# A change to a kernel

A Trainium2 kernel in raw Bass. Each change is traced through the code before it is run; then its result is given, and at the end why.

## The inputs

From the reference program:

~~~python
kernel_name = 'mk_recurrent_d1_jaxref_r4_699e76'
~~~

The reference program's inputs, by name, type and shape:

~~~text
L0_attn_x: float32 [4, 512, 512]
L0_attn_wq: float32 [2048, 512]
L0_attn_wk: float32 [512, 512]
L0_attn_wv: float32 [512, 512]
L0_attn_wo: float32 [512, 2048]
L0_ffn_gate_w: float32 [512, 1536]
L0_ffn_up_w: float32 [512, 1536]
L0_ffn_down_w: float32 [1536, 512]
L0_ffn_gate_scale: float32 [1536]
L0_ffn_up_scale: float32 [1536]
L0_ffn_down_scale: float32 [512]
~~~

## The kernel

This version passes the check below. Parts that the changes do not touch are left out, as marked.

~~~python
from contextlib import ExitStack
import concourse.bass as bass
from concourse import mybir
F32 = mybir.dt.float32
F32R = mybir.dt.float32r
I32 = mybir.dt.int32
ALU = mybir.AluOpType
ACT = mybir.ActivationFunctionType
P = 128
NB, S, D = 4, 512, 512
H, HKV, DH = 16, 4, 128
FF = 1536
EPS = 1e-5
KT = D // P
TT = S // P
MT = FF // P
NG = HKV
HG = H // HKV
PT = 1 + HG
ROT = DH // 2
HALF = S // 2
BLOCKS = [(2, 0, 2, 2, 2), (2, 2, 2, 2, 2), (3, 0, HG, 3, 1), (0, 0, HG, 1, 1), (1, 0, HG, 1, 1), (0, 0, HG, 0, 1)]
NBL = len(BLOCKS)
OTILES = [(slice(0, 2), slice(HALF, S)), (slice(2, 4), slice(HALF, S)),
          (slice(0, HG), slice(P, 2 * P)), (slice(0, HG), slice(0, P))]
ODONE = [2, 2, 4, 5]
OF_BLOCK = [0, 1, None, 2, 2, 3]
NOT = len(OTILES)
LAG = 3
VD = HALF // P
QD = HG // 2
SC = QD
NEL = SC + NBL
SRING = 5
HEAD = 3
RRING = 3
FLAG = 2
FRING = 3
PARTS = 3
XRING = 6
ORDER = [1, 2, 3, 0]
LGROUPS = [(0, 2), (2, 4), (4, 8), (8, 12), (12, 16)]
SLABS = 2
WRING = 3
WHOLE = PARTS * KT * P
GU = 2 * KT * P
PIECES = ([(m, c * KT * P, (c + 1) * KT * P) for c0, c1 in ((0, 2), (2, PARTS)) for m in range(SLABS) for c in range(c0, c1)]
          + [(m, 0, WHOLE) for m in range(SLABS, MT)])
NPIECES = len(PIECES)
UNITS = [(s, m) for m in range(MT) for s in (0, 1)] + [(s, m) for s in (2, 3) for m in range(MT)]
NU = len(UNITS)
UNIT = {sm: u for u, sm in enumerate(UNITS)}
TRING = 3
QK = 1 + HG
VT_AT = {(2, m): 2 * TT + m for m in range(TT)} | {(3, m): 3 * TT + m for m in range(TT)}
NV = NB * TT
VSLOT = 2
VFIRST = 4
SPILL = 4
LND = 4
DECAY_JOBS = [(2, 0), (2, 1), (0, 0), (0, 1), (1, 0), (1, 1), (3, 0), (3, 1)]
REFETCH = {2: 0, 3: 1, 4: 0, 5: 1}
VD_AT = {}
for x, t in enumerate((1, 3, 5, 7, 9, 11, 13, 15)):
    for half in range(2):
        VD_AT[2 + (t + half) // MT, (t + half) % MT] = (x, half)
AW_FROM = 6
EXP_MASK = 0x7F800000
F8_SCALE = 1.5 * 2.0**20
F8_FLOOR = 1.5 * 2.0**14
def attention_mlp_kernel(nc, x_nat, x_t, attn_w, wv_tab, out_w, mlp_w, scales, rope_tab, decay_tab, q_decay_tab,
                         k_decay_tab, ident_in, out):
    ctx = ExitStack()
    with ctx:
        sem = lambda name: ctx.enter_context(nc.semaphore(name))
        def sb(name, shape, dt=F32, scope=ctx):
            return scope.enter_context(nc.sbuf_tensor(name, shape, dt))
        v_dram = nc.dram_tensor("v_split", (NB, NG, P, 2, TT, DH), F32, kind="Internal").ap()
        vd_dram = nc.dram_tensor("v_decayed", (NB, NG, P, VD, 2, S), F32, kind="Internal").ap()
        xn_dram = nc.dram_tensor("xn_split", (NB, P, 2, KT, S), F32, kind="Internal").ap()
        g_dram = nc.dram_tensor("mlp_gate", (KT, P, NB * S), F32, kind="Internal").ap()
# ... lines 82 to 125 left out
        rot1 = sb("rot1", [P, RRING, S])
# ... lines 127 to 138 left out
        ow = sb("ow", [P, 2, HG, D], F32R)
        o_r = sb("o_r", [P, 2, HG, S], F32R)
        acc = sb("acc", [P, NB, KT, S])
        fin = stage_all[:].rearrange("p (u t) s -> p u t s", t=2)
        bank = [ctx.enter_context(nc.psum_tensor(f"bank{i}", [P, 512], F32)) for i in range(8)]
# ... lines 144 to 146 left out
        o_ps = [bank[3], bank[6], bank[7], bank[3]]
        inter_ps = o_ps[0:2]
        proj_ps = [bank[4], bank[5], bank[0], bank[1], bank[2]]
        out_ps = [bank[4], bank[6], bank[5], bank[4]]
        def st_bank(n):
            return bank[7] if is_first(n) else bank[3]
        tail_ps = [[bank[5], bank[0], bank[4], bank[1]], [bank[2], bank[6], bank[7], bank[5]]]
        TAIL = [(half, u) for half in (1, 0) for u in range(KT)]
        def tail_in(u):
            return tail_sb[:, :, u, :]
        def proj_bank(n, tile):
            return ([bank[4], bank[5], bank[6], bank[4], bank[5]] if is_first(n) else proj_ps)[tile]
        kt_ps = bank[7]
        def v_bank(v):
            return bank[4 + v] if v < TT else bank[v - TT] if v < 2 * TT else bank[7]
        def v_slot(v):
            return v_first[v % VFIRST // 2][:, v % 2] if v < 2 * TT else vs[:, v % VSLOT]
        def v_ring(v):
            return (v % VFIRST, v // VFIRST) if v < 2 * TT else (VFIRST + v % VSLOT, (v - 2 * TT) // VSLOT)
        def xn_of(s):
            return xn12[:, s - 1] if s in (1, 2) else xn0[:]
# ... lines 168 to 173 left out
        fin_ld = [sem(f"fin_ld{u}") for u in range(KT)]
        stored = [sem(f"stored{u}") for u in range(KT)]
        tail_ld = [sem(f"tail_ld{u}") for u in range(KT)]; tail_stored = sem("tail_stored")
# ... lines 177 to 195 left out
        fin_p = sem("fin_p"); fin_d = sem("fin_d")
        tail_out = sem("tail_out"); tail_acc = sem("tail_acc"); tail_p = sem("tail_p"); tail_d = sem("tail_d")
        block = ctx.enter_context(nc.Block())
        def ln_ps(i):
            return bank[i % TT] if i < 2 * TT else bank[7]
        def ready(m, down=False):
            if m < SLABS:
                return 2 * SLABS + m + 1 if down else 2 * m + 2
            return PARTS * SLABS + 2 * (m - SLABS) + (2 if down else 1)
        def slot(e):
            return (e + VD) % SRING
        def prior(n, e):
            return n * NEL + (e - SRING + 1 if e >= SRING else e + SRING - NEL + 1 if e < NEL - SRING else e - NEL + 1)
        def run_steps(eng, step):
            def group(g, final):
                step(g * NB, g, 0, start=True, final=final)
                with eng.Fori(1, NB - 1) as b:
                    step(b + g * NB, g, b, final=final)
                step(g * NB + (NB - 1), g, NB - 1, edge=not final, final=final, last=final)
            group(0, False)
            with eng.Fori(1, NG - 1) as g:
                group(g, False)
            group(NG - 1, True)
        @block.sync
        def _(sp):
            def load_x(i):
                if i >= XRING:
                    sp.wait_ge(ln_t, i - XRING + 1)
                sp.dma_start(stage[:, i % XRING, :], x_nat[ORDER[i // TT], :, i % TT, :]).then_inc(x_in[i % XRING], 16)
            def load_piece(q):
                m, c0, c1 = PIECES[q]
                sp.dma_start(wst[:, m, c0:c1], mlp_w[m, :, c0:c1]).then_inc(w_first[q], 16)
            def load_w(m):
                if m >= WRING:
                    sp.wait_ge(w_ready, ready(m - WRING, down=True))
                sp.dma_start(wst[:, m % WRING, :], mlp_w[m]).then_inc(w_in[m % WRING], 16)
            def spill_xn(s):
                sp.wait_ge(ln_lo, TT * (s + 1))
                sp.dma_start(xn_dram[ORDER[s]], xn_of(s).bitcast(F32)).then_inc(xn_out0 if s == 0 else xn_out, 16)
            def spill_last(i):
                a, k = i // 2, i % 2 * 2
                sp.wait_ge(ln_lo, NB * TT)
                sp.dma_start(xn_dram[ORDER[NB - 1], :, a, k:k + 2, :], xn0[:, a, k:k + 2, :].bitcast(F32)).then_inc(xn_out, 16)
            def store_gates(s):
                for d in range(KT):
                    sp.wait_ge(gate_d, s * KT + d + 1)
                    sp.dma_start(g_dram[d, :, bass.ts(ORDER[s], S)], gout[:, d, :]).then_inc(gate_out, 16)
            def load_decay(g):
                sp.dma_start(decay[:], decay_tab[g]).then_inc(decay_in, 16)
                sp.dma_start(q_decay[:], q_decay_tab[g]).then_inc(decay_in, 16)
            def load_aw(g):
                sp.dma_start(stage[:, 0:PT, :], attn_w[g]).then_inc(aw_in, 16)
            def store_v(v):
                s, j = divmod(v, TT)
                sp.wait_ge(v_lo, v + 1)
                for part in range(2):
                    sp.dma_start(v_dram[ORDER[s], :, :, part, j, :].rearrange("g p e -> p g e"),
                                 v_slot(v)[:, part]).then_inc(v_out[v_ring(v)[0]], 16)
            def fetch_v(x):
                s, j = DECAY_JOBS[x]
                r = REFETCH[x]
                if x == 2:
                    for i in range(VFIRST):
                        sp.wait_ge(v_out[i], 32 * (2 * TT // VFIRST))
                sp.wait_ge(v_out[VFIRST + r], 32 * (TT // VSLOT))
                if x >= 4:
                    sp.wait_ge(raw_d, x - 1)
                for part in range(2):
                    sp.dma_start(vs[:, r, part], v_dram[ORDER[s], :, :, part, j, :].rearrange("g p e -> p g e")).then_inc(v_back[r], 16)
            def store_vd(x, half):
                s, j = DECAY_JOBS[x]
                for g in (2 * half, 2 * half + 1):
                    y = NG * x + g
                    sp.wait_ge(vd_lo, y + 1)
                    sp.dma_start(vd_dram[ORDER[s], g, :, j], vd_split[:, y % 2].bitcast(F32)).then_inc(vd_out[y % 2], 16)
# ... lines 271 to 327 left out
            def load_v(b, g):
                sp.dma_start(v_r[:].bitcast(F32), v_dram[b, g]).then_inc(v_in, 16)
            def load_vd(b, g):
                sp.dma_start(vd_r[:].bitcast(F32), vd_dram[b, g]).then_inc(vd_in, 16)
# ... lines 332 to 335 left out
            def load_xn(n, b):
                sp.wait_ge(proj_d, n * PT + PT)
                sp.dma_start(xn0[:].bitcast(F32), xn_dram[b]).then_inc(xn_in, 16)
            def load_fin(b, u):
                if b >= 1:
                    sp.wait_ge(stored[u], 16 * b)
                sp.dma_start(fin[:, u, 0, :], x_t[u, :, bass.ts(b, S)]).then_inc(fin_ld[u], 16)
                sp.dma_start(fin[:, u, 1, :], g_dram[u, :, bass.ts(b, S)]).then_inc(fin_ld[u], 16)
            def store_fin(b, u):
                sp.wait_ge(fin_d, b * KT + u + 1)
                sp.dma_start(out[u, :, bass.ts(b, S)], fin[:, u, 0, :]).then_inc(stored[u], 16)
            def group(g, final):
                for b in range(NB):
# ... lines 349 to 369 left out
                        load_v((b + 1) % NB, g + (b + 1) // NB)
                    if final and b < NB - 1:
                        store_fin(b, 0)
                    if not (final and b >= NB - 2):
                        load_xn(n + 1, (b + 2) % NB)
                    if final and b < NB - 1:
                        if b == NB - 2:
                            load_tail(0)
                        for u in range(1, KT):
                            store_fin(b, u)
                            if b < NB - 2:
                                load_fin(b + 1, u - 1)
                            else:
                                load_tail(u)
                        if b < NB - 2:
                            load_fin(b + 1, KT - 1)
            def load_tail(u):
                tokens = slice((NB - 1) * S, NB * S)
                if u == 0:
                    sp.wait_ge(proj_d, NG * NB * PT)
                sp.dma_start(tail_in(u)[:, 0, :], x_t[u, :, tokens]).then_inc(tail_ld[u], 16)
                sp.dma_start(tail_in(u)[:, 1, :], g_dram[u, :, tokens]).then_inc(tail_ld[u], 16)
            def last_stores():
                for k, (half, u) in enumerate(TAIL):
                    sp.wait_ge(tail_d, k + 1)
                    sp.dma_start(out[u, :, bass.ts((NB - 1) * 2 + half, HALF)],
                                 tail_in(u)[:, 0, bass.ts(half, HALF)]).then_inc(tail_stored, 16)
            load_xn(0, 1)
            store_gates(3)
            with sp.Fori(0, NG - 1) as g:
                group(g, False)
            group(NG - 1, True)
            last_stores()
            for u in range(KT):
                sp.wait_ge(stored[u], 16 * (NB - 1))
            sp.wait_ge(tail_stored, 16 * len(TAIL))
        @block.scalar
        def _(act):
            def norm(i):
                act.wait_ge(rstd_d, i // TT + 2)
                act.activation(stage[:, i % XRING, :], stage[:, i % XRING, :], ACT.Identity,
                               bias=nmr[:, i:i + 1], scale=rstd[:, i:i + 1]).then_inc(normed, 1)
            def norm_hi(i):
                s, j = divmod(i, TT)
                act.wait_ge(ln_t, i + 1)
                if i == 3 * TT:
                    act.wait_ge(xn_out0, 16)
                act.copy(xn_of(s)[:, 0, :, bass.ts(j, P)],
                         ln_ps(i)[:].rearrange("p (k c) -> p k c", k=KT)).then_inc(ln_hi, 1)
            def w_floor(q):
                m, c0, c1 = PIECES[q]
                act.wait_ge(k_exp, q + 1)
                act.activation(mag[:, c0:c1], mag[:, c0:c1], ACT.Relu, bias=floor_b[:],
                               scale=F8_SCALE).then_inc(k_made, 1)
            def silu_gate(s, m):
                u = UNIT[s, m]
                act.wait_ge(gu_done, 2 * u + 1)
                if s == 0 and m >= 2:
                    act.wait_ge(f_lo, m - 1)
                elif s >= 2:
                    act.wait_ge(f_lo, (s - 1) * MT + m + 1)
                if s == 1 and m in (KT, KT + 2):
                    act.wait_ge(v_out[2 + (m - KT) // 2], 32 * (2 * TT // VFIRST))
                dst = fz0[:, m % 2, :] if s == 0 else f_all[:, m, :]
                act.activation(dst, gu_ps[(2 * u) % 3][:], ACT.Silu, scale=scale_sb[:, m:m + 1]).then_inc(silu_d, 1)
            def fuse_hi(e):
                s, m = divmod(e, MT)
                act.wait_ge(f_d, UNIT[s, m] + 1)
                if e >= FRING:
                    act.wait_ge(down_d, e - FRING + 1)
                src = fz0[:, m % 2, :] if s == 0 else f_all[:, m, :]
                act.copy(fsplit[:, e % FRING, 0, :], src).then_inc(f_hi, 1)
            def gates(s):
                act.wait_ge(down_d, s * MT + MT)
                if s >= 1:
                    act.wait_ge(gate_out, s * (16 * KT))
                for d in range(KT):
                    act.activation(gout[:, d, :], down_ps[d][:], ACT.Silu,
                                   scale=scale_sb[:, 2 * MT + d:2 * MT + d + 1]).then_inc(gate_d, 1)
            def aw_split_hi(g, t):
                act.wait_ge(aw_in, g * 16 + 16)
                act.copy(aw[:, 0, t, :, :], stage[:, t, :]).then_inc(aw_hi, 1)
            def wv_split_hi(k):
                act.wait_ge(wv_in[k], 16)
                act.copy(wv[:, 0, k, :], wv_raw[:, k, :]).then_inc(wv_hi, 1)
# ... lines 455 to 466 left out
            def vd_round(x, half):
                for g in (2 * half, 2 * half + 1):
                    y = NG * x + g
                    act.wait_ge(vd_m, y + 1)
                    if y >= 2:
                        act.wait_ge(vd_out[y % 2], 16 * (y // 2))
                    act.copy(vd_split[:, y % 2, 0, :], vd_sb[:, y % 2, :]).then_inc(vd_hi, 1)
# ... lines 474 to 539 left out
            def ow_split_hi(g, h):
                act.wait_ge(ow_in, g * 16 + 16)
                if h == 0:
                    act.wait_ge(out_d, g * (NB * KT) + KT)
                act.copy(ow[:, 0, h, :], stage[:, h, :]).then_inc(ow_hi, 1)
            def qk_round(n, r):
                first = is_first(n)
                act.wait_ge(qk_sum, n * QK + r + 1)
                if not first:
                    act.wait_ge(score_d, n * NBL)
                dst = k_r[:, 0, :] if r == 0 else q_r[:, 0, r - 1, :]
                act.copy(dst, rot1[:, r % RRING, :]).then_inc(qk_hi, 1)
            def turn(n, r):
                first = is_first(n)
                ps = proj_bank(n, r)
                act.wait_ge(proj_d, n * PT + r + 1)
                if r >= RRING:
                    act.wait_ge(qk_sum, n * QK + r - RRING + 1)
                elif r == 0 and not first:
                    act.wait_ge(qk_sum, n * QK)
                act.copy(rot2[0:ROT, r % RRING, :], ps[ROT:, :])
                act.copy(rot2[ROT:, r % RRING, :], ps[0:ROT, :]).then_inc(turned, 1)
            def kn_round(n):
                act.wait_ge(kt_d, n + 1)
                act.copy(kn_r[:, 0, :, :], kt_ps[:, 0:HALF].rearrange("p (t e) -> p t e", t=VD)).then_inc(kn_hi, 1)
            def st_round(n):
                act.wait_ge(state_d, n + 1)
                act.copy(st_r[:, 0, :, :], st_bank(n)[:].rearrange("p (h e) -> p h e", h=HG)).then_inc(st_hi, 1)
            def decayed_round(n, e):
                if e < SC:
                    act.wait_ge(q_decayed, n * HG + 2 * e + 2)
                else:
                    act.wait_ge(decayed, n * NBL + e - SC + 1)
                if e >= SRING:
                    act.wait_ge(d_used, prior(n, e))
                else:
                    if_later(n, lambda: act.wait_ge(d_used, prior(n, e)))
                act.copy(d_r[:, slot(e), 0, :], d_sb[:, slot(e), :]).then_inc(d_hi, 1)
            def projections(n, beside={}):
                for other in beside.get(0, ()):
                    other()
                for r in range(1, QK):
                    for other in beside.get(r, ()):
                        other()
                    turn(n, r)
                    qk_round(n, r - 1)
                    for other in beside.get(-r, ()):
                        other()
                    if r == 2:
                        kn_round(n)
                for other in beside.get(QK, ()):
                    other()
                decayed_round(n, 0)
                qk_round(n, QK - 1)
                decayed_round(n, 1)
                for other in beside.get("state", ()):
                    other()
                st_round(n)
            def o_round(n, i):
                act.wait_ge(d_used, n * NEL + SC + ODONE[i] + 1)
                if i == 0:
                    act.wait_ge(out_d, n * KT + KT)
                hs, qs = OTILES[i]
                act.copy(o_r[:, 0, hs, qs], o_ps[i][:].rearrange("p (h c) -> p h c", h=hs.stop - hs.start)).then_inc(o_hi, 1)
            def step(n, g, b, start=False, edge=False, final=False, last=False):
                for t in range(HEAD, NBL):
                    decayed_round(n, SC + t)
                    if edge and t == HEAD:
                        aw_split_hi(g + 1, 0)
                for i in range(2):
                    o_round(n, i)
                if edge:
                    aw_split_hi(g + 1, 1)
                elif not last:
                    turn(n + 1, 0)
                for i in range(2, NOT):
                    o_round(n, i)
                if edge:
                    aw_split_hi(g + 1, 2)
                    turn(n + 1, 0)
                if last:
                    return
                beside = {}
                if edge:
                    beside = {r: [lambda t=t: aw_split_hi(g + 1, t) for t in ts] for r, ts in ((0, (3, 4)),)}
                if start:
                    beside = {r: [lambda h=h: ow_split_hi(g, h) for h in hs] for r, hs in ((0, (0, 1, 2)), (1, (3,)))}
                projections(n + 1, beside)
                for t in range(HEAD):
                    decayed_round(n + 1, SC + t)
            first = (NB - 1) * MT
            gates(NB - 2)
            fuse_hi(first + 1)
            turn(0, 0)
            fuse_hi(first + 2)
            projections(0, {1: [lambda: fuse_hi(first + 3)], -1: [lambda: fuse_hi(first + 4)],
                            2: [lambda: fuse_hi(first + 5)],
                            3: [lambda: fuse_hi(first + 6), lambda: fuse_hi(first + 7)],
                            4: [lambda: fuse_hi(first + 8), lambda: fuse_hi(first + 9)],
                            QK: [lambda: fuse_hi(first + 10), lambda: fuse_hi(first + 11)],
                            "state": [lambda: gates(NB - 1)]})
            for t in range(HEAD):
                decayed_round(0, SC + t)
            run_steps(act, step)
        @block.vector
        def _(dve):
            def tile_stats(i):
                dve.wait_ge(x_in[i % XRING], 16 * (i // XRING + 1))
                dve.bn_stats(stats[:, i, :], stage[:, i % XRING, :]).then_inc(stats_d, 1)
            def mean_var(grp):
                i0, i1 = LGROUPS[grp]
                dve.wait_ge(stats_d, i1)
                for i in range(i0, i1):
                    dve.bn_aggr(mv[:, i, :], stats[:, i, :]).then_inc(aggr_d, 1)
                dve.wait_ge(aggr_d, i1)
                dve.tensor_scalar(rs[:, 0, i0:i1], mv[:, i0:i1, 1], EPS, None, ALU.add).then_inc(var_d, 1)
            def inv_std(grp):
                i0, i1 = LGROUPS[grp]
                c = 3 * grp
                guess = rs[:, 1, i0:i1]
                dve.wait_ge(pow_d, grp + 1)
                dve.tensor_tensor(rs[:, 2, i0:i1], guess, rs[:, 0, i0:i1], ALU.mult).then_inc(newton, 1)
                dve.wait_ge(newton, c + 1)
                dve.scalar_tensor_tensor(out=rs[:, 3, i0:i1], in0=rs[:, 2, i0:i1], scalar=-0.5, in1=guess,
                                         op0=ALU.mult, op1=ALU.mult).then_inc(newton, 1)
                dve.wait_ge(newton, c + 2)
                dve.scalar_tensor_tensor(out=rstd[:, i0:i1], in0=rs[:, 3, i0:i1], scalar=1.5, in1=guess,
                                         op0=ALU.add, op1=ALU.mult).then_inc(newton, 1)
                dve.wait_ge(newton, c + 3)
                dve.scalar_tensor_tensor(out=nmr[:, i0:i1], in0=mv[:, i0:i1, 0], scalar=-1.0, in1=rstd[:, i0:i1],
                                         op0=ALU.mult, op1=ALU.mult).then_inc(rstd_d, 1)
            def norm(i):
                dve.wait_ge(rstd_d, 1 if i < LGROUPS[0][1] else 2)
                dve.tensor_scalar(stage[:, i % XRING, :], stage[:, i % XRING, :], rstd[:, i:i + 1], nmr[:, i:i + 1],
                                  ALU.mult, ALU.add).then_inc(normed, 1)
            def norm_lo(i):
                s, j = divmod(i, TT)
                dve.wait_ge(ln_hi, i + 1)
                hi, lo = (xn_of(s)[:, part, :, bass.ts(j, P)] for part in range(2))
                dve.tensor_tensor(lo, ln_ps(i)[:].rearrange("p (k c) -> p k c", k=KT), hi.bitcast(F32),
                                  ALU.subtract).then_inc(ln_lo, 1)
# ... lines 681 to 706 left out
            def fuse(s, m):
                u = UNIT[s, m]
                f = fz0[:, m % 2, :] if s == 0 else f_all[:, m, :]
                dve.wait_ge(gu_done, 2 * u + 2)
                dve.wait_ge(silu_d, u + 1)
                dve.scalar_tensor_tensor(out=f, in0=gu_ps[(2 * u + 1) % 3][:], scalar=scale_sb[:, MT + m:MT + m + 1],
                                         in1=f, op0=ALU.mult, op1=ALU.mult).then_inc(f_d, 1)
            def wv_split_lo(k):
                dve.wait_ge(wv_hi, k + 1)
                dve.tensor_tensor(wv[:, 1, k, :], wv_raw[:, k, :], wv[:, 0, k, :].bitcast(F32), ALU.subtract).then_inc(wv_lo, 1)
            def v_rest(v):
                dve.wait_ge(v_hi, v + 1)
                dve.tensor_tensor(v_slot(v)[:, 1].bitcast(F32R), v_bank(v)[:].rearrange("p (g e) -> p g e", g=NG),
                                  v_slot(v)[:, 0], ALU.subtract).then_inc(v_lo, 1)
# ... lines 721 to 736 left out
            def vd_rest(x, half):
                for g in (2 * half, 2 * half + 1):
                    y = NG * x + g
                    dve.wait_ge(vd_hi, y + 1)
                    dve.tensor_tensor(vd_split[:, y % 2, 1, :], vd_sb[:, y % 2, :], vd_split[:, y % 2, 0, :].bitcast(F32),
                                      ALU.subtract).then_inc(vd_lo, 1)
            def aw_split_lo(g, t):
                dve.wait_ge(aw_hi, g * PT + t + 1)
                dve.tensor_tensor(aw[:, 1, t, :, :],
                                  stage[:, t, :].rearrange("p (k c) -> p k c", k=KT),
                                  aw[:, 0, t, :, :].bitcast(F32), ALU.subtract).then_inc(aw_lo, 1)
# ... lines 748 to 834 left out
            def ow_split_lo(g, h):
                dve.wait_ge(ow_hi, g * HG + h + 1)
                dve.tensor_tensor(ow[:, 1, h, :], stage[:, h, :], ow[:, 0, h, :].bitcast(F32),
                                  ALU.subtract).then_inc(ow_lo, 1)
            dve.wait_ge(rope_in, 16)
            def rotate(n, r):
                first = is_first(n)
                dve.wait_ge(turned, n * QK + r + 1)
                if r >= RRING:
                    dve.wait_ge(qk_lo, n * QK + r - RRING + 1)
                    if r == RRING:
                        dve.wait_ge(kt_d, n + 1)
                    else:
                        dve.wait_ge(q_decayed, n * HG + r - RRING)
                elif r == 0 and not first:
                    dve.wait_ge(qk_lo, n * QK)
                    dve.wait_ge(q_decayed, n * HG)
                dve.tensor_tensor(rot1[:, r % RRING, :], proj_bank(n, r)[:], rope[:, 0, :], ALU.mult)
                dve.tensor_tensor(rot2[:, r % RRING, :], rot2[:, r % RRING, :], rope[:, 1, :],
                                  ALU.mult).then_inc(rot_d, 1)
            def qk_rest(n, r):
                dve.wait_ge(qk_hi, n * QK + r + 1)
                dst, hi = (k_r[:, 1, :], k_r[:, 0, :]) if r == 0 else (q_r[:, 1, r - 1, :], q_r[:, 0, r - 1, :])
                dve.tensor_tensor(dst, rot1[:, r % RRING, :], hi.bitcast(F32), ALU.subtract).then_inc(qk_lo, 1)
            def q_decay_head(n, h):
                e = h // 2
                if h % 2 == 0:
                    if_later(n, lambda: dve.wait_ge(d_lo, prior(n, e)))
                dve.tensor_tensor(d_sb[:, slot(e), bass.ts(h % 2, HALF)], rot1[:, (h + 1) % RRING, HALF:S],
                                  q_decay[:, h, :], ALU.mult).then_inc(q_decayed, 1)
            def kn_rest(n):
                dve.wait_ge(kn_hi, n + 1)
                dve.tensor_tensor(kn_r[:, 1, :, :], kt_ps[:, 0:HALF].rearrange("p (t e) -> p t e", t=VD),
                                  kn_r[:, 0, :, :].bitcast(F32), ALU.subtract).then_inc(kn_lo, 1)
            def st_rest(n):
                dve.wait_ge(st_hi, n + 1)
                dve.tensor_tensor(st_r[:, 1, :, :], st_bank(n)[:].rearrange("p (h e) -> p h e", h=HG),
                                  st_r[:, 0, :, :].bitcast(F32), ALU.subtract).then_inc(st_lo, 1)
            def projections(n, g, tables=None, beside={}, after={}):
                for other in beside.get(0, ()):
                    other()
                for r in range(1, QK):
                    for other in beside.get(r, ()):
                        other()
                    rotate(n, r)
                    qk_rest(n, r - 1)
                    if r == 2:
                        kn_rest(n)
                    if r == 2 and tables is not None:
                        dve.wait_ge(decay_in, tables * 32 + 32)
                    if r >= 2:
                        q_decay_head(n, r - 2)
                    for other in after.get(r, ()):
                        other()
                qk_rest(n, QK - 1)
                q_decay_head(n, HG - 1)
            def decay_block(n, t):
                j, h0, nh, i0, ni = BLOCKS[t]
                e = SC + t
                dve.wait_ge(score_d, n * NBL + t + 1)
                if e >= SRING:
                    dve.wait_ge(d_lo, prior(n, e))
                else:
                    if_later(n, lambda: dve.wait_ge(d_lo, prior(n, e)))
                by_head = lambda ap: ap.rearrange("p (h i c) -> p h i c", h=nh, i=ni)
                dve.tensor_tensor(by_head(d_sb[:, slot(e), :]), by_head(sc_ps[t % TRING][:]),
                                  decay[:, h0:h0 + nh, i0 - j:i0 - j + ni, :], ALU.mult).then_inc(decayed, 1)
            def o_rest(n, i):
                dve.wait_ge(o_hi, n * NOT + i + 1)
                hs, qs = OTILES[i]
                dve.tensor_tensor(o_r[:, 1, hs, qs], o_ps[i][:].rearrange("p (h c) -> p h c", h=hs.stop - hs.start),
                                  o_r[:, 0, hs, qs].bitcast(F32), ALU.subtract).then_inc(o_lo, 1)
            def accumulate(n, g, b, u):
                dve.wait_ge(out_d, n * KT + KT + u + 1)
                if is_first(g):
                    dve.tensor_copy(acc[:, b, u, :], out_ps[u][:]).then_inc(acc_d, 1)
                    return
                dve.tensor_tensor(acc[:, b, u, :], out_ps[u][:], acc[:, b, u, :], ALU.add).then_inc(acc_d, 1)
            def finish(n, b, u):
                dve.wait_ge(acc_d, n * KT + KT + u + 1)
                dve.wait_ge(fin_ld[u], b * 32 + 32)
                dve.tensor_tensor(fin[:, u, 1, :], acc[:, b, u, :], fin[:, u, 1, :], ALU.mult).then_inc(fin_p, 1)
                dve.wait_ge(fin_p, b * KT + u + 1)
                dve.tensor_tensor(fin[:, u, 0, :], fin[:, u, 1, :], fin[:, u, 0, :], ALU.add).then_inc(fin_d, 1)
            def tail_piece(k):
                half, u = TAIL[k]
                b, cols = NB - 1, bass.ts(half, HALF)
                x, gate = tail_in(u)[:, 0, cols], tail_in(u)[:, 1, cols]
                dve.wait_ge(tail_out, k + 1)
                dve.tensor_tensor(acc[:, b, u, cols], tail_ps[k // KT][u][:, 0:HALF], acc[:, b, u, cols],
                                  ALU.add).then_inc(tail_acc, 1)
                dve.wait_ge(tail_ld[u], 32)
                dve.wait_ge(tail_acc, k + 1)
                dve.tensor_tensor(gate, acc[:, b, u, cols], gate, ALU.mult).then_inc(tail_p, 1)
                dve.wait_ge(tail_p, k + 1)
                dve.tensor_tensor(x, gate, x, ALU.add).then_inc(tail_d, 1)
            def step(n, g, b, start=False, edge=False, final=False, last=False):
                def collect(u):
                    accumulate(n, g, b, u)
                    if final and u < KT - 1:
                        finish(n, b, u)
                for t in range(HEAD, NBL):
                    decay_block(n, t)
                    if edge and t == HEAD:
                        aw_split_lo(g + 1, 0)
                for i in range(2):
                    o_rest(n, i)
                if edge:
                    aw_split_lo(g + 1, 1)
                elif not last:
                    rotate(n + 1, 0)
                for i in range(2, NOT):
                    o_rest(n, i)
                if final and not start:
                    finish(n - 1, b - 1, KT - 1)
                if edge:
                    aw_split_lo(g + 1, 2)
                    rotate(n + 1, 0)
                if not last:
                    beside = {}
                    if edge:
                        beside = {r: [lambda t=t: aw_split_lo(g + 1, t) for t in ts] for r, ts in ((0, (3, 4)),)}
                    if start:
                        beside = {r: [lambda h=h: ow_split_lo(g, h) for h in hs] for r, hs in ((0, (0, 1, 2)), (1, (3,)))}
                    after = {r: [lambda u=r - 2: collect(u)] for r in (2, 3, 4)}
                    projections(n + 1, g + 1 if edge else g, g + 1 if edge else None, beside, after)
                if last:
                    for k in range(len(TAIL)):
                        tail_piece(k)
                    return
                st_rest(n + 1)
                for t in range(HEAD):
                    decay_block(n + 1, t)
                collect(KT - 1)
            rotate(0, 0)
            projections(0, 0, 0)
            st_rest(0)
            for t in range(HEAD):
# ... lines 973 to 977 left out
        def _(pool):
            pool.memset(floor_b[:], -F8_FLOOR).then_inc(floor_c, 1)
            pool.memset(minus_half[:], -0.5).then_inc(pow_c, 1)
            pool.wait_ge(pow_c, 1)
            def power(grp):
                i0, i1 = LGROUPS[grp]
                pool.wait_ge(var_d, grp + 1)
                pool.tensor_tensor(rs[:, 1, i0:i1], rs[:, 0, i0:i1], minus_half[:, 0:i1 - i0], ALU.pow).then_inc(pow_d, 1)
            def fuse_rest(e):
                s, m = divmod(e, MT)
                src = fz0[:, m % 2, :] if s == 0 else f_all[:, m, :]
                pool.wait_ge(f_hi, e + 1)
                pool.tensor_tensor(fsplit[:, e % FRING, 1, :], src, fsplit[:, e % FRING, 0, :].bitcast(F32),
                                   ALU.subtract).then_inc(f_lo, 1)
# ... lines 992 to 1004 left out
            def decayed_rest(n, e):
                pool.wait_ge(d_hi, n * NEL + e + 1)
                pool.tensor_tensor(d_r[:, slot(e), 1, :], d_sb[:, slot(e), :],
                                   d_r[:, slot(e), 0, :].bitcast(F32), ALU.subtract).then_inc(d_lo, 1)
            def projections(n, beside={}):
                for r in range(QK):
                    for other in beside.get(r, ()):
                        other()
                    pool.wait_ge(rot_d, n * QK + r + 1)
                    pool.tensor_tensor(rot1[:, r % RRING, :], rot1[:, r % RRING, :], rot2[:, r % RRING, :],
                                       ALU.add).then_inc(qk_sum, 1)
                for other in beside.get(QK, ()):
                    other()
                for e in range(SC):
                    decayed_rest(n, e)
            def step(n, g, b, start=False, edge=False, final=False, last=False):
                for t in range(HEAD, NBL):
                    decayed_rest(n, SC + t)
                if last:
                    return
                projections(n + 1)
                for t in range(HEAD):
                    decayed_rest(n + 1, SC + t)
            first = (NB - 1) * MT
            fuse_rest(first + 1)
            projections(0, {1: [lambda: fuse_rest(first + 2), lambda: fuse_rest(first + 3)],
# ... lines 1031 to 1038 left out
        def _(pe):
            def products(dst, pairs, start=True, stop=True):
                for x, (a, b) in enumerate(pairs):
                    last = pe.matmul(dst, a, b, start=start and x == 0, stop=stop and x == len(pairs) - 1)
                return last
            SPLIT = [(0, 0), (0, 1), (1, 0)]
            def v_part(v, parts):
                s, j = divmod(v, TT)
                for x in parts:
                    a, c = SPLIT[x]
                    last = products(v_bank(v)[:], [(xn_of(s)[:, a, k, bass.ts(j, P)], wv[:, c, k, :]) for k in range(KT)],
                                    start=x == 0, stop=x == len(SPLIT) - 1)
                return last
            def v_first_high(v):
                pe.wait_ge(ln_hi, v + 1)
                if v == 0:
                    pe.wait_ge(wv_hi, KT)
                v_part(v, (0,))
            def v_first_rest(v):
                if v == 0:
                    pe.wait_ge(wv_lo, KT)
                pe.wait_ge(ln_lo, v + 1)
                v_part(v, (1, 2)).then_inc(v_d, 1)
            def v_tile(v):
                if v < 2 * TT:
                    pe.wait_ge(ln_lo, v + 1)
                elif v in (2 * TT, 3 * TT):
                    pe.wait_ge(ln_lo, v + TT)
                else:
                    pe.wait_ge(v_lo, v)
                v_part(v, range(len(SPLIT))).then_inc(v_d, 1)
            def ln_transpose(i):
                pe.wait_ge(normed, i + 1)
# ... lines 1072 to 1080 left out
            def free_bank(q):
                if q >= 3:
                    pe.wait_ge(f_d if (q - 3) % 2 else silu_d, (q - 3) // 2 + 1)
                else:
                    pe.wait_ge(v_lo, q + 1)
            def gate_up_half(u, side, part):
                s, m = UNITS[u]
                return products(gu_ps[(2 * u + side) % 3][:], [(gu_w[:, m, side, k, :], xn_of(s)[:, part, k, :]) for k in range(KT)],
                                start=(part == 0), stop=(part == 1))
# ... lines 1090 to 1168 left out
            def transpose_k(n):
                pe.wait_ge(qk_sum, n * QK + 1)
                if not is_first(n):
                    pe.wait_ge(o_lo, (n - 1) * NOT + 3)
                else:
                    pe.wait_ge(v_lo, NV)
                for j in range(VD):
                    last = pe.transpose(kt_ps[:, bass.ts(j, P)], rot1[:, 0, bass.ts(j, P)], ident[:])
                last.then_inc(kt_d, 1)
            def state(n):
                pe.wait_ge(kn_lo, n + 1)
                if_later(n, lambda: pe.wait_ge(o_lo, n * NOT))
                pe.wait_ge(vd_in, n * 16 + 16)
                for j in range(VD):
                    last = products(st_bank(n)[:], [(kn_r[:, a, j, :], vd_r[:, j, c, :]) for a, c in SPLIT],
                                    start=(j == 0), stop=(j == VD - 1))
                last.then_inc(state_d, 1)
            def inter(n):
                pe.wait_ge(st_lo, n + 1)
                if is_first(n):
                    pe.wait_ge(gate_d, NB * KT)
                else:
                    pe.wait_ge(acc_d, n * KT + 2)
                for x in range(QD):
                    pe.wait_ge(d_lo, n * NEL + x + 1)
                    tile = inter_ps[x][:].rearrange("p (h c) -> p h c", h=2)
                    for h in range(2):
                        last = products(tile[:, h, :], [(st_r[:, a, 2 * x + h, :], d_r[:, slot(x), c, bass.ts(h, HALF)])
                                                        for a, c in SPLIT], start=(h == 0), stop=False)
                    last.then_inc(d_used, 1)
            def projections(n, g_edge=None, skip_first=1, beside={}):
                for tile in range(skip_first, PT):
                    project(n, tile, g_edge)
                    if tile == 2:
                        transpose_k(n)
                    for other in beside.get(tile, ()):
                        other()
            def scores(n, t):
                j, h0, nh, i0, ni = BLOCKS[t]
                if t >= TRING:
                    pe.wait_ge(decayed, n * NBL + t - TRING + 1)
                else:
                    pe.wait_ge(qk_lo, n * QK + 1 + h0 + nh)
                    if is_first(n):
                        pe.wait_ge(gate_d, (NB - 1) * KT + t + 1)
                products(sc_ps[t % TRING][:], [(k_r[:, a, bass.ts(j, P)], q_r[:, c, h0:h0 + nh, i0 * P:(i0 + ni) * P])
                                               for a, c in SPLIT]).then_inc(score_d, 1)
            def times_v(n, t):
                j, h0, nh, i0, ni = BLOCKS[t]
# ... lines 1218 to 1221 left out
                if t == NBL - 1:
                    pe.wait_ge(o_lo, n * NOT + 1)
                pe.wait_ge(d_lo, n * NEL + e + 1)
                if OF_BLOCK[t] is None:
# ... lines 1226 to 1228 left out
                    last.then_inc(d_used, 1)
                else:
                    x = OF_BLOCK[t]
                    products(o_ps[x][:], pairs(slice(0, S)), start=t in (3, 5), stop=t in ODONE).then_inc(d_used, 1)
            def last_out_projection(n):
                pe.wait_ge(acc_d, n * KT + KT)
                for k, (half, u) in enumerate(TAIL):
                    if u == 0:
                        pe.wait_ge(o_lo, n * NOT + (NOT if half == 0 else 2))
                    if k == len(TAIL) - 1:
                        pe.wait_ge(tail_acc, 1)
                    products(tail_ps[k // KT][u][:, 0:HALF], [(ow[:, a, h, bass.ts(u, P)], o_r[:, c, h, bass.ts(half, HALF)])
                                                              for h in range(HG) for a, c in SPLIT]).then_inc(tail_out, 1)
            def out_projection(n, g, u):
                if u == 0:
                    pe.wait_ge(rot_d, n * QK + QK + 1)
                elif u == 2:
                    pe.wait_ge(rot_d, n * QK + QK + 2)
                elif u == KT - 1:
                    pe.wait_ge(acc_d, n * KT + KT + 1)
                products(out_ps[u][:], [(ow[:, a, h, bass.ts(u, P)], o_r[:, c, h, :])
                                        for h in range(HG) for a, c in SPLIT]).then_inc(out_d, 1)
            def step(n, g, b, start=False, edge=False, final=False, last=False):
                g_edge = g + 1 if edge else None
                for t in range(HEAD, NBL + LAG):
                    if t < NBL:
                        scores(n, t)
                    if t == NBL and not last:
                        project(n + 1, 0, g_edge)
                    if t >= LAG:
                        times_v(n, t - LAG)
                if last:
                    last_out_projection(n)
                    return
                def first_out():
                    pe.wait_ge(o_lo, n * NOT + NOT)
                    if start:
                        pe.wait_ge(ow_lo, g * HG + HG)
                    out_projection(n, g, 0)
                projections(n + 1, g_edge, beside={2: [first_out], 3: [lambda: out_projection(n, g, 1)],
                                                   4: [lambda: out_projection(n, g, 2)]})
                state(n + 1)
                out_projection(n, g, KT - 1)
                for t in range(HEAD):
                    scores(n + 1, t)
                inter(n + 1)
            first = (NB - 1) * MT
            project(0, 0, 0)
            down(first)
            project(0, 1, 0)
# ... lines 1279 to 1295 left out
def is_first(n):
    return isinstance(n, int) and n == 0
def if_later(n, wait):
    if not is_first(n):
        wait()
# ... lines 1301 to 1316 left out
    return rope, c(decay), c(q_decay), c(k_decay), np.eye(P, dtype=f)
def kernel(L0_attn_x, L0_attn_wq, L0_attn_wk, L0_attn_wv, L0_attn_wo, L0_ffn_gate_w, L0_ffn_up_w, L0_ffn_down_w,
# ... lines 1319 to 1340 left out
    args = [nc.dram_tensor(f"in_{k}", a.shape, F32, kind="ExternalInput").ap() for k, a in arrays.items()]
    out = nc.dram_tensor("out_t", (KT, P, NB * S), F32, kind="ExternalOutput").ap()
# ... lines 1343 to 1347 left out
~~~

## The check

Each version is built for the chip and then run in the instruction-level simulator with its race detector on. The run must end, and the outputs must be finite and agree with the reference within bounds. A version can fail by a data race, a semaphore race, a deadlock, NaN or inf, wrong values, a read of memory that it has not written, or a refusal by the build. The simulator fills memory that was never written with NaN and refuses most reads of bytes that still belong to an earlier tile.

## Change 1, to the kernel above

~~~diff
--- before.py
+++ after.py
@@ -150,8 +150,8 @@
         out_ps = [bank[4], bank[6], bank[5], bank[4]]
         def st_bank(n):
             return bank[7] if is_first(n) else bank[3]
-        tail_ps = [[bank[5], bank[0], bank[4], bank[1]], [bank[2], bank[6], bank[7], bank[5]]]
-        TAIL = [(half, u) for half in (1, 0) for u in range(KT)]
+        tail_ps = [bank[5], bank[0], bank[4], bank[1], bank[2], bank[6]]
+        TAIL = [(0, slice(HALF, S)), (1, slice(HALF, S)), (2, slice(0, S)), (3, slice(0, S)), (0, slice(0, HALF)), (1, slice(0, HALF))]
         def tail_in(u):
             return tail_sb[:, :, u, :]
         def proj_bank(n, tile):
@@ -373,16 +373,16 @@
                     if not (final and b >= NB - 2):
                         load_xn(n + 1, (b + 2) % NB)
                     if final and b < NB - 1:
-                        if b == NB - 2:
-                            load_tail(0)
-                        for u in range(1, KT):
-                            store_fin(b, u)
-                            if b < NB - 2:
+                        store_fin(b, 1)
+                        if b < NB - 2:
+                            load_fin(b + 1, 0)
+                            for u in range(2, KT):
+                                store_fin(b, u)
                                 load_fin(b + 1, u - 1)
-                            else:
+                            load_fin(b + 1, KT - 1)
+                        else:
+                            for u in range(KT):
                                 load_tail(u)
-                        if b < NB - 2:
-                            load_fin(b + 1, KT - 1)
             def load_tail(u):
                 tokens = slice((NB - 1) * S, NB * S)
                 if u == 0:
@@ -390,10 +390,12 @@
                 sp.dma_start(tail_in(u)[:, 0, :], x_t[u, :, tokens]).then_inc(tail_ld[u], 16)
                 sp.dma_start(tail_in(u)[:, 1, :], g_dram[u, :, tokens]).then_inc(tail_ld[u], 16)
             def last_stores():
-                for k, (half, u) in enumerate(TAIL):
+                for k, (u, cols) in enumerate(TAIL):
+                    if k in (2, 3):
+                        store_fin(NB - 2, k)
                     sp.wait_ge(tail_d, k + 1)
-                    sp.dma_start(out[u, :, bass.ts((NB - 1) * 2 + half, HALF)],
-                                 tail_in(u)[:, 0, bass.ts(half, HALF)]).then_inc(tail_stored, 16)
+                    sp.dma_start(out[u, :, (NB - 1) * S + cols.start:(NB - 1) * S + cols.stop],
+                                 tail_in(u)[:, 0, cols]).then_inc(tail_stored, 16)
             load_xn(0, 1)
             store_gates(3)
             with sp.Fori(0, NG - 1) as g:
@@ -595,6 +597,7 @@
                 for other in beside.get("state", ()):
                     other()
                 st_round(n)
+                decayed_round(n, SC)
             def o_round(n, i):
                 act.wait_ge(d_used, n * NEL + SC + ODONE[i] + 1)
                 if i == 0:
@@ -625,7 +628,7 @@
                 if start:
                     beside = {r: [lambda h=h: ow_split_hi(g, h) for h in hs] for r, hs in ((0, (0, 1, 2)), (1, (3,)))}
                 projections(n + 1, beside)
-                for t in range(HEAD):
+                for t in range(1, HEAD):
                     decayed_round(n + 1, SC + t)
             first = (NB - 1) * MT
             gates(NB - 2)
@@ -638,7 +641,7 @@
                             4: [lambda: fuse_hi(first + 8), lambda: fuse_hi(first + 9)],
                             QK: [lambda: fuse_hi(first + 10), lambda: fuse_hi(first + 11)],
                             "state": [lambda: gates(NB - 1)]})
-            for t in range(HEAD):
+            for t in range(1, HEAD):
                 decayed_round(0, SC + t)
             run_steps(act, step)
         @block.vector
@@ -886,8 +889,9 @@
                         q_decay_head(n, r - 2)
                     for other in after.get(r, ()):
                         other()
+                dve.wait_ge(qk_sum, n * QK + QK)
+                q_decay_head(n, HG - 1)
                 qk_rest(n, QK - 1)
-                q_decay_head(n, HG - 1)
             def decay_block(n, t):
                 j, h0, nh, i0, ni = BLOCKS[t]
                 e = SC + t
@@ -917,11 +921,11 @@
                 dve.wait_ge(fin_p, b * KT + u + 1)
                 dve.tensor_tensor(fin[:, u, 0, :], fin[:, u, 1, :], fin[:, u, 0, :], ALU.add).then_inc(fin_d, 1)
             def tail_piece(k):
-                half, u = TAIL[k]
-                b, cols = NB - 1, bass.ts(half, HALF)
+                u, cols = TAIL[k]
+                b, width = NB - 1, cols.stop - cols.start
                 x, gate = tail_in(u)[:, 0, cols], tail_in(u)[:, 1, cols]
                 dve.wait_ge(tail_out, k + 1)
-                dve.tensor_tensor(acc[:, b, u, cols], tail_ps[k // KT][u][:, 0:HALF], acc[:, b, u, cols],
+                dve.tensor_tensor(acc[:, b, u, cols], tail_ps[k][:, 0:width], acc[:, b, u, cols],
                                   ALU.add).then_inc(tail_acc, 1)
                 dve.wait_ge(tail_ld[u], 32)
                 dve.wait_ge(tail_acc, k + 1)
@@ -931,7 +935,7 @@
             def step(n, g, b, start=False, edge=False, final=False, last=False):
                 def collect(u):
                     accumulate(n, g, b, u)
-                    if final and u < KT - 1:
+                    if final and u < KT - 2:
                         finish(n, b, u)
                 for t in range(HEAD, NBL):
                     decay_block(n, t)
@@ -945,25 +949,27 @@
                     rotate(n + 1, 0)
                 for i in range(2, NOT):
                     o_rest(n, i)
-                if final and not start:
-                    finish(n - 1, b - 1, KT - 1)
-                if edge:
-                    aw_split_lo(g + 1, 2)
-                    rotate(n + 1, 0)
-                if not last:
-                    beside = {}
-                    if edge:
-                        beside = {r: [lambda t=t: aw_split_lo(g + 1, t) for t in ts] for r, ts in ((0, (3, 4)),)}
-                    if start:
-                        beside = {r: [lambda h=h: ow_split_lo(g, h) for h in hs] for r, hs in ((0, (0, 1, 2)), (1, (3,)))}
-                    after = {r: [lambda u=r - 2: collect(u)] for r in (2, 3, 4)}
-                    projections(n + 1, g + 1 if edge else g, g + 1 if edge else None, beside, after)
                 if last:
                     for k in range(len(TAIL)):
                         tail_piece(k)
                     return
+                if final and not start:
+                    for u in (KT - 2, KT - 1):
+                        finish(n - 1, b - 1, u)
+                if edge:
+                    aw_split_lo(g + 1, 2)
+                    rotate(n + 1, 0)
+                beside = {}
+                if edge:
+                    beside = {r: [lambda t=t: aw_split_lo(g + 1, t) for t in ts] for r, ts in ((0, (3, 4)),)}
+                if start:
+                    beside = {r: [lambda h=h: ow_split_lo(g, h) for h in hs] for r, hs in ((0, (0, 1, 2)), (1, (3,)))}
+                after = {r: [lambda u=r - 2: collect(u)] for r in (2, 3)}
+                projections(n + 1, g + 1 if edge else g, g + 1 if edge else None, beside, after)
                 st_rest(n + 1)
-                for t in range(HEAD):
+                decay_block(n + 1, 0)
+                collect(KT - 2)
+                for t in range(1, HEAD):
                     decay_block(n + 1, t)
                 collect(KT - 1)
             rotate(0, 0)
@@ -1017,10 +1023,18 @@
                     other()
                 for e in range(SC):
                     decayed_rest(n, e)
+            def finish(n, b, u):
+                pool.wait_ge(acc_d, n * KT + KT + u + 1)
+                pool.wait_ge(fin_ld[u], b * 32 + 32)
+                pool.tensor_tensor(fin[:, u, 1, :], acc[:, b, u, :], fin[:, u, 1, :], ALU.mult).then_inc(fin_p, 1)
+                pool.wait_ge(fin_p, b * KT + u + 1)
+                pool.tensor_tensor(fin[:, u, 0, :], fin[:, u, 1, :], fin[:, u, 0, :], ALU.add).then_inc(fin_d, 1)
             def step(n, g, b, start=False, edge=False, final=False, last=False):
                 for t in range(HEAD, NBL):
                     decayed_rest(n, SC + t)
                 if last:
+                    for u in (KT - 2, KT - 1):
+                        finish(n - 1, b - 1, u)
                     return
                 projections(n + 1)
                 for t in range(HEAD):
@@ -1232,13 +1246,13 @@
                     products(o_ps[x][:], pairs(slice(0, S)), start=t in (3, 5), stop=t in ODONE).then_inc(d_used, 1)
             def last_out_projection(n):
                 pe.wait_ge(acc_d, n * KT + KT)
-                for k, (half, u) in enumerate(TAIL):
-                    if u == 0:
-                        pe.wait_ge(o_lo, n * NOT + (NOT if half == 0 else 2))
-                    if k == len(TAIL) - 1:
-                        pe.wait_ge(tail_acc, 1)
-                    products(tail_ps[k // KT][u][:, 0:HALF], [(ow[:, a, h, bass.ts(u, P)], o_r[:, c, h, bass.ts(half, HALF)])
-                                                              for h in range(HG) for a, c in SPLIT]).then_inc(tail_out, 1)
+                for k, (u, cols) in enumerate(TAIL):
+                    if k == 0:
+                        pe.wait_ge(o_lo, n * NOT + 2)
+                    elif k == 2:
+                        pe.wait_ge(o_lo, n * NOT + NOT)
+                    products(tail_ps[k][:, 0:cols.stop - cols.start], [(ow[:, a, h, bass.ts(u, P)], o_r[:, c, h, cols])
+                                                                       for h in range(HG) for a, c in SPLIT]).then_inc(tail_out, 1)
             def out_projection(n, g, u):
                 if u == 0:
                     pe.wait_ge(rot_d, n * QK + QK + 1)
@@ -1266,10 +1280,10 @@
                         pe.wait_ge(ow_lo, g * HG + HG)
                     out_projection(n, g, 0)
                 projections(n + 1, g_edge, beside={2: [first_out], 3: [lambda: out_projection(n, g, 1)],
-                                                   4: [lambda: out_projection(n, g, 2)]})
+                                                   4: [lambda: scores(n + 1, 0), lambda: out_projection(n, g, 2)]})
                 state(n + 1)
                 out_projection(n, g, KT - 1)
-                for t in range(HEAD):
+                for t in range(1, HEAD):
                     scores(n + 1, t)
                 inter(n + 1)
             first = (NB - 1) * MT
~~~

### Trace

1. Hunks in order.
 - `tail_ps`/`TAIL`: six pieces (u0 hi, u1 hi, u2 whole, u3 whole, u0 lo, u1 lo) on banks 5, 0, 4, 1, 2, 6.
 - sync group: at b=2 of the final group only `store_fin(b, 0)` and `(b, 1)` precede four `load_tail`.
 - `last_stores`: `store_fin(2, k)` at k=2, 3; new column slices.
 - scalar: `decayed_round(n, SC)` joins `projections`; the loops start at 1.
 - vector `projections`: `q_decay_head(n, 3)` moves before `qk_rest(n, 4)` with a `qk_sum` wait.
 - `tail_piece`: new widths; `collect` finishes u<2; u=2, 3 are finished a step later; `decay_block(n+1, 0)` comes before `collect(2)`.
 - gpsimd: `finish` for u=2, 3 of block b=2 in the last step.
 - tensor: `last_out_projection` waits; `scores(n+1, 0)` moves ahead of `out_projection(n, g, 2)`.

2. Numbers: KT=4, NBL=6, SC=2, NEL=8, QK=5, NOT=4, HEAD=3, SRING=5, NG=4; last n is 15.

3. Does `scores(n+1, 0)` deadlock? It waits `qk_lo >= (n+1)*5+1+0+2` (BLOCKS[0] has h0=0, nh=2), so k, q0 and q1 are needed, from `qk_rest(n+1, 2)`. The vector engine runs that in loop r=3, before `after[3]`, which is `collect(1)`. `collect(1)` needs `out_d >= n*4+6`, from `out_projection(n, g, 1)` at tile 3, issued earlier by the tensor engine. `collect(0)` at r=2 needs tile 2's product. No cycle there.

4. `out_projection(n, g, 2)` waits `rot_d >= n*5+7`, rotation 1 of n+1, already done. It writes bank[5]; tile 1 of n+1 was in proj_ps[1]=bank[5], freed by rotation 1. `sc_ps` is unprinted, so its bank cannot be named. Scores of t=0 previously followed `state` and the u=3 projection, whose wait is `acc_d >= n*4+5`. Is anything in sc bank 0 still unread? For n+1 projection tiles use banks 4, 5, 0, 1, 2. The sc_ps banks are probably three of those: if sc_ps[0] is bank[0], it holds tile 2, read by `turn(n+1, 2)` and `rotate(n+1, 2)`. The qk_lo wait on q1 (r=2) covers rotate 2: `qk_rest(2)` follows `qk_hi`, which needs `qk_sum`, which needs `rot_d` for r=2. If it were bank[2] (tile 4), it would not be covered. The TRING order of t=0, 1, 2 against tiles 2, 3, 4 fits: t=1 needs 5*(n+1)+5, t=2 `1+2+2`, hence q3 and r=4; t=0 needs only r=2. Bank 0 for t=0 is the consistent reading, and the author's tile-4 placement fits it, though the line is unseen.

5. For n=0 the head scores are outside the step and first-step waits remain. Previous use of sc bank 0 by t=3 of n: read by `decay_block(n, 3)`, and tile 2 (if bank 0) was already written after it under `project`, unprinted.

6. `scores` writes `k_r`/`q_r`? No, it reads them. `qk_round(n+1, r)` for later heads waits `score_d >= (n+1)*6`; that counts scores through t=5 of n, all issued earlier. `score_d` order is unchanged.

7. Scalar: `decayed_round(n+1, SC)` after `st_round(n+1)` is the same sequence as before: the loop's t=0 directly followed `projections`. So its order is unchanged, at start too.

8. Vector `projections`: `q_decay_head(n, 3)` reads rot1 slot (4)%3=1 after `qk_sum >= n*5+5`, the gpsimd add of r=4. Earlier `qk_rest` implied that through `qk_hi`. Its h=3 is odd, so no `d_lo` wait; h=2 did it. It increments `q_decayed` to n*4+4. `decayed_round(n, 1)` on scalar needs `2*1+2=4`; scalar runs `decayed_round(n, 0)`, `qk_round(n, 4)`, then that. `qk_round(4)` needs `qk_sum` only. No cycle. Next-step `rotate(n+1, 0)` waits `qk_lo` and `q_decayed`, so rot1 reuse is covered; for r=4 `q_decayed >= n*4+1` is covered too.

9. `decay_block(n+1, 0)` before `collect(2)`: it needs `score_d >= (n+1)*6+1`, issued before `out_projection(n, g, 2)`. It follows `st_rest(n+1)`, which needs `st_hi`, needing `state(n+1)`. Tensor order: scores 0, out u=2, state, out u=3. `state` needs `kn_lo`, `o_lo`, `vd_in`: none depends on `collect(2)`. `out_projection(u=3)` waits `acc_d n*4+5`, from `collect(0)`. `inter(n+1)` waits `acc_d >= (n+1)*4+2`; `acc_d` counts from n*4+4 offset: after step n, collect u gives n*4+u+1 plus... `finish` waits `acc_d >= n*KT+KT+u+1`, so a first KT come from elsewhere, presumably in unseen lines. `inter(n+1)` thus wants (n+1)*4+2 = n*4+4+2, that is `collect(1)`: bank[6] out_ps[1] read. Met by r=3.

10. Does the delay of `collect(2)` expose bank[5] (out_ps[2])? Its next writer is `project(n+2, 1)`, whose wait is unprinted. Its old place was r=4 of `projections`, and the new place is before `decay_block(n+1, 1)`. Tensor order helps: `times_v(n+1, …)` needs `d_lo` of blocks, and t=1 onward blocks are decayed after `collect(2)`; `project(n+2, 1)` runs after `times_v` t=5 of n+1. That chain decay→scalar→gpsimd `d_lo`→tensor closes it transitively. Out_ps[3]=bank[4] is likewise unchanged.

11. Is `d_r`/`d_sb` slot timing altered? `decay_block` e=2 <5 waits `prior`: e<NEL-SRING=3, so n*8+2+5-8+1 = n*8+0: all 8 of earlier n. Unchanged.

12. `scores` at t=0 against `after[4]`: the key was removed, so `collect(2)` runs once. Accumulate counts stay four per step: u=0, 1, 2, 3 in order.

13. Finishes. Final group steps b=0..3 (n=12..15); group calls `step(start)` for b=0, Fori b=1..2, then last. `collect` finishes u=0, 1; the vector finish of u=2, 3 happens in step b≥1 not last: b=1, 2 finish blocks 0, 1. Gpsimd finishes block 2. `fin_p >= b*4+u+1`: order per block 0,1,2,3 kept; block 0's 2, 3 precede block 1's 0, 1. For block 2: vector does 0, 1 (fin_p 9, 10), gpsimd 2, 3 (11, 12). Gpsimd's u=2 waits `acc_d >= 14*4+4+3=63`, which follows the vector's `collect(2)` of step 14, issued after `finish(1)`; but is fin_p 10 already reached?

14. The vector's `finish(14, 2, 1)` second op waits `fin_p >= 10` before issue, and `collect(2)` follows on the vector queue, so `acc_d`=63 implies fin_p=10. fin_d 10, however: the last add's completion is not explicitly waited. The vector queue is strict FIFO and increments attach to completion, so fin_d=10 precedes `acc_d`=63. Gpsimd then takes fin_p to 11, then 12; fin_d to 11, 12. A semaphore written from two engines is ordered by that chain. `store_fin(2, 2)` waits fin_d 11: met only by gpsimd u=2. `fin_p>=11` on gpsimd: own increment. Ordered.

15. Does the Fori in the final group make `b` a register? `finish(n-1, b-1, u)` uses `acc[:, b-1, …]` as before. On gpsimd the last step has b=NB-1 as a plain 3 and n=15 if `g` is 3. Operands are all F32 SBUF; `acc` is written by vector under `acc_d`. Legal, mult and add.

16. Sync: group b=1: `store_fin(1, 0)`, `load_xn` skipped? `final and b>=2` skips, so b=1 does it; store 1, load_fin(2,0), store 2 (fin_d 7, done in vector step b=2)... Previously u=3 of block b was deferred to the next step; now u=2 also. At sync b=1, `store_fin(1,2)` waits for vector step n=14's finish after its o_rest. Before it, are the loads needed by step n=14 already issued? `load_xn(14, 3)` precedes; `load_v`/`load_vd` positions are partly left out. u=3 had the same delayed point, and vd/v for n+1 come before in each group iteration. But `load_fin(b+1, 1)` follows `store_fin(b, 2)`.

17. Cycle test: vector step 14 does finish(13's 2, 3) early, before `collect(0)`; so stores of u=2 and 3 proceed, then load_fin(2,1..3). Sync b=2 work then issues `load_v` for n=15. `finish` u=2 needs `fin_ld[2]` of b-1, issued in the earlier iteration: load_fin(1,2) follows store_fin(0,3), finished in step 13 early. Fine. What does `load_vd(15)` need? It was already behind `store_fin(13's 3)`. No cycle.

18. Tail loads: `load_tail(u)` at b=2 after `store_fin(2, 1)`, fin_d 10. Is `tail_sb` aliased with `fin` (stage_all)? `tail_sb` is unprinted. Before, load_tail(0) preceded stores of u=1..3, and load_tail(3) followed store_fin(2,3) by issue only, without waiting `stored`; so it is likely not aliased with `fin`. Thus it is likely elsewhere, free after `proj_d >= 80`: xn or aw space. The gpsimd fin access is then separate.

19. Tail banks at n=15. Piece 0 → bank 5, after `acc_d >= 64` and `o_lo >= 62`. bank 5's collect(2) is inside `acc_d` 64. bank 0, piece 1; bank 4, piece 2 whole (out_ps[3] read in 64); bank 1, piece 3; bank 2, piece 4; bank 6, piece 5, formerly k=5 too. Banks 0, 1, 2 may be sc_ps: scores t=3..5 read by decay blocks before `o_rest` on vector; `times_v` t=5 waits `d_lo`. Closed. Bank 6 is o_ps[1]: read by `o_rest(1)`, `o_lo` 62. Banks 3, 7 are o tiles 2, 3 and are unused. Bank 4 whole width 512 fits. Same five-plus-one banks as before, distinct now.

20. Columns of `o_r`: OTILES 0, 1 cover hi halves, 2 and 3 lo halves; pieces 0, 1 wait `o_lo` 62 (two tiles), piece 2 waits 64. Does `o_lo` cover both parts? `o_rest` follows `o_hi`. Yes.

21. Tail pieces and output: u2, u3 whole; u0, u1 two halves; all columns covered. `acc` readers: gpsimd reads acc[:, 2], tail writes acc[:, 3]. `tail_stored` expects 16*6. `tail_d` six. Waits `tail_ld` 32 hold.

22. Final `stored[u] >= 48`: u=2, 3 get three stores each, the third in `last_stores`. `store_fin(2, 2)` waits gpsimd, which needs acc_d, fin_ld[2] at 96: load_fin(2, u) issued at b=1. No cycle. Vector in the last step no longer finishes block 2; the early `return` precedes it.

23. Gpsimd finish beside tail: different SBUF bytes; shared port contention only affects time.

24. The riskiest access is `scores(n+1, 0)` into its score bank before `state`, whose bank line is unseen; the qk_lo wait up to q1 orders it behind rotation 2 and fits bank 0. Next is the shared `fin_p`/`fin_d`, ordered by `acc_d` 63. For n+1's first score after block t=3 of n, the bank had been reused safely by tile 2 under this reading. No printed line produces a failure, so a pass is forecast, with the two-engine semaphore as the remaining doubt.

Verdict before the run: it passes the check (chance of passing: 66 in 100).

### Result

The version passed the check. It also gave the right result on a Trainium2 chip.

## Why change 1 passed

A near version failed with a data race:

~~~text
RaceCondition: Single-core race (core 0)
READ(rot1) without proper synchronization with prior op WRITE(rot1) which is DVE instruction #295, but this READ is only synchronized with DVE instructions through #292.
Prior Instruction I-2784 : DVE TensorTensor wait:S[q_decayed]>=1 out=[dt.float32@rot1_set+512:[[1536, 128], [1, 512]]] in=[dt.float32@bank5_set:[[512, 128], [1, 512]], dt.float32@rope_set:[[1024, 128], [1, 512]]] op=AluOpType.mult 
Current Instruction I-2789 : DVE TensorTensor out=[dt.float32@d_sb_set+1792:[[2560, 128], [1, 256]]] in=[dt.float32@rot1_set+768:[[1536, 128], [1, 256]], dt.float32@q_decay_set+768:[[1024, 128], [1, 256]]] op=AluOpType.mult  update:S[q_decayed]++1
~~~

From that version to this one:

~~~diff
--- before.py
+++ after.py
@@ -890,4 +890,5 @@
                     for other in after.get(r, ()):
                         other()
+                dve.wait_ge(qk_sum, n * QK + QK)
                 q_decay_head(n, HG - 1)
                 qk_rest(n, QK - 1)
~~~

The weakest place is the end of the vector engine's `projections`, where `q_decay_head(n, HG - 1)` now precedes `qk_rest(n, QK - 1)`. The head reads `rot1[:, (h + 1) % RRING, HALF:S]`, slot 1 for h=3. `rotate(n, 4)` writes that slot and gpsimd then adds `rot2` into it, raising `qk_sum`. In the passing kernel `qk_rest` came first: its `qk_hi` wait follows `qk_round`, which waits `qk_sum` for `n * QK + 5`. Moving the head forward loses that chain, and `dve.wait_ge(qk_sum, n * QK + QK)` restores it.

The near version lacks only this line. Its message names the pair: the write at `rot1_set+512` from `bank5_set`, which is `rotate(0, 4)`, and the read at `rot1_set+768`, slot 1's second half. The same instruction writes `d_sb_set+1792` and reads `q_decay_set+768`, both fitting h=3. The vector engine was synchronized only through #292, while the write is #295.

The message shows the vector write alone. By the code the gpsimd add is unordered too, so the head could have read an unsummed value (not run). The deciding rule, that on the vector engine a same-engine read after a write needs a wait or an explicit drain, is what the message enforces; the Trainium skill's VectorE page says that the DRAIN after each op does not make such a read safe.

The trace in hindsight. The forecast was right. Step 8 decided it: it tied `qk_sum >= n*5+5` to slot 1 and to the lost `qk_hi` chain, though step 24 ranked other places as riskier.

False: step 8, "`qk_round(4)` needs `qk_sum` only": for later n it also waits `score_d >= n * NBL`. Step 4, "t=2 `1+2+2`": `BLOCKS[2]` has h0=0, nh=4, so 1+0+4, also 5. Step 19, "Same five-plus-one banks as before": the old list used seven banks, bank 7 among them; the new uses six.

Steps 4, 5, 9, 10, 18 and 19 lean on unprinted lines (`sc_ps`, `project`, the `acc_d` offset, `tail_sb`). The pass settles the early-score and `fin_p`/`fin_d` doubts for the checker, and the result on the chip was right.

To carry over. When a vector instruction is moved ahead of another, list the waits the later one used to perform for it, and check that a slot written by the same engine and then updated by gpsimd is still waited for by the final writer's semaphore, or by a chain that follows it, as `qk_hi` follows `qk_sum` here.
